# A change to a kernel

A Trainium2 kernel in raw Bass. Each change is traced through the code before it is run; then its result is given, and at the end why.

## The inputs

From the reference program:

~~~python
kernel_name = 'mk_xattn_seq_d1_seqx_r4_a8b0ba'
_drawn_inputs = setup_inputs
def setup_inputs(seed: int=0):
    np.random.seed(seed)
    _w = jnp.asarray
    def _rec_inputs():
        import jax
        import jax.numpy as jnp
        _rk = jax.random.key(seed)
        x = -0.0003929 + 0.9999 * jax.random.normal(jax.random.fold_in(_rk, 1), (1, 2048, 256), jnp.float32)
        _lenS = 2048 - jax.random.randint(jax.random.fold_in(_rk, 7), (1,), 0, max(1, 2048 // 4) + 1, jnp.int32)
        _lenS2 = 1601 - jax.random.randint(jax.random.fold_in(_rk, 8), (1,), 0, max(1, 1601 // 4) + 1, jnp.int32)
        _ctx_1024P = jax.random.normal(jax.random.fold_in(_rk, 11), (1, 16, 256), jnp.float32)
        _ctx_1024c = jax.random.dirichlet(jax.random.fold_in(_rk, 511), 0.3 * jnp.ones((16,), jnp.float32), (1, 1601))
        _ctx_1024t = jnp.einsum('bsk,bkd->bsd', _ctx_1024c, _ctx_1024P)
        _ctx_1024t = _ctx_1024t * jax.lax.rsqrt(jnp.mean(jnp.square(_ctx_1024t)) + 1e-12) * 0.953939
        ctx_1024 = 0.000227908 + 0.99994 * (_ctx_1024t + 0.3 * jax.random.normal(jax.random.fold_in(_rk, 611), (1, 1601, 256), jnp.float32))
        itok_BxS_0_255 = jax.random.randint(jax.random.fold_in(_rk, 12), (1, 2048), 0, 64, jnp.int32)
        return (x, ctx_1024, itok_BxS_0_255)
    x, ctx_1024, itok_BxS_0_255 = _rec_inputs()
    def _L0_xattn_setup():
        import jax, jax.numpy as jnp
        import numpy as np
        import math
        EPS_RMS = 1.1920929e-07
        EPS_DEN = 1e-06
        def rmsnorm(x, gamma):
            ms = jnp.mean(x * x, axis=-1, keepdims=True)
            return x * jax.lax.rsqrt(ms + EPS_RMS) * gamma
        key = jax.random.key(seed)
        ks = jax.random.split(key, 8)
        B, T, K, D = (4, 1024, 64, 256)
        x_tokens = jax.random.normal(ks[0], (B, T, D), dtype=jnp.float32)
        ctx = jax.random.normal(ks[1], (B, K, D), dtype=jnp.float32)
        idx = jnp.sort(jax.random.randint(ks[2], (B, T), 0, K), axis=-1)
        s = 1.0 / math.sqrt(D)
        Wq = jax.random.normal(ks[3], (D, D), dtype=jnp.float32) * s
        Wk = jax.random.normal(ks[4], (D, D), dtype=jnp.float32) * s
        Wv = jax.random.normal(ks[5], (D, D), dtype=jnp.float32) * s
        Wo = jax.random.normal(ks[6], (D, D), dtype=jnp.float32) * s
        return {'x_tokens': x_tokens, 'ctx': ctx, 'ctx_index_per_token': idx, 'gamma_q': jnp.ones((D,), jnp.float32), 'gamma_kv': jnp.ones((D,), jnp.float32), 'Wq': Wq, 'Wk': Wk, 'Wv': Wv, 'Wo': Wo}
    _L0_xattn_all = _L0_xattn_setup()
    _L0_xattn_in = {k: v for k, v in _L0_xattn_all.items() if k in ('gamma_q', 'gamma_kv', 'Wq', 'Wk', 'Wv', 'Wo')}
    del _L0_xattn_all
    return {'x': x, 'ctx_1024': ctx_1024, 'itok_BxS_0_255': itok_BxS_0_255, 'L0_xattn_gamma_q': _L0_xattn_in['gamma_q'], 'L0_xattn_gamma_kv': _L0_xattn_in['gamma_kv'], 'L0_xattn_Wq': _L0_xattn_in['Wq'], 'L0_xattn_Wk': _L0_xattn_in['Wk'], 'L0_xattn_Wv': _L0_xattn_in['Wv'], 'L0_xattn_Wo': _L0_xattn_in['Wo']}
def setup_inputs(seed=0):
    import zlib
    import numpy as np
    out = dict(_drawn_inputs(seed))
    spreads = {'L0_xattn_gamma_q': (1.0, 0.2), 'L0_xattn_gamma_kv': (1.0, 0.2)}
    factors = {}
    for name, (base, spread) in spreads.items():
        noise = np.random.default_rng([zlib.crc32(name.encode()), seed]).standard_normal(out[name].shape)
        drawn = base * np.exp(spread * noise) if base else spread * noise
        out[name] = jnp.asarray(drawn.astype(out[name].dtype))
    for name, factor in factors.items():
        out[name] = (out[name] * factor).astype(out[name].dtype)
    return out
~~~

## The kernel

This version passes the check below. Parts that the changes do not touch are left out, as marked.

~~~python
from contextlib import ExitStack
import numpy as np
import concourse.bass as bass
from concourse import mybir
F32 = mybir.dt.float32
F32R = mybir.dt.float32r
I32 = mybir.dt.int32
ALU = mybir.AluOpType
ACT = mybir.ActivationFunctionType
AX_X = mybir.AxisListType.X
P = 128
EPS_RMS = 1.1920929e-07
EPS_DEN = 1e-06
HEADS = 16
NEIGHBOURS = 3
KEYS = 1601
HALF = P // 2
BLOCKS = -(-(KEYS + 1) // HALF)
ALIAS = BLOCKS * HALF - 1
ROWS = BLOCKS * HALF + 2
def local_attention(nc, x, x_t, ctx, ctx_t, index_row, index_cols, gamma_q, gamma_kv, wq_t, wkv_t, wo_t, y):
    T, D = x.shape
    HD = D // HEADS
    C = D // P
    PAIR = 2 * P
    PAIRS = T // PAIR
    LAST = PAIRS - 1
    ND = NEIGHBOURS * D
    G = 2 * ND
    NH = 2 * NEIGHBOURS * HEADS
    BOUND = EPS_DEN * HD
    SQUARE_SCALE = (BOUND / D) ** 0.5
    with ExitStack() as stack:
        def sb(name, shape, dt=F32):
            return stack.enter_context(nc.sbuf_tensor(name, shape, dt))
        def sem(name):
            return stack.enter_context(nc.semaphore(name))
# ... lines 38 to 41 left out
        gkv = sb("gkv", [P, C])
# ... lines 43 to 52 left out
        cx = sb("cx", [P, NEIGHBOURS, D])
        cx_sq = sb("cx_sq", [P, D])
# ... lines 55 to 66 left out
        xt = sb("xt", [P, 2, C, PAIR])
        x_sq = sb("x_sq", [P, D])
        bound = sb("bound", [P, T // P])
        onehot = sb("onehot", [P, T], F32R)
        q = sb("q", [P, 2, 2, D])
        prod = sb("prod", [P, G])
        score = sb("score", [P, NH])
        weight = sb("weight", [P, NH])
        total = sb("total", [P, 2 * HEADS])
        total_b = sb("total_b", [P, 2 * HEADS])
        inverse = sb("inverse", [P, 2 * HEADS])
        weight_n = sb("weight_n", [P, NH])
        wv = sb("wv", [P, 2, G])
        part = sb("part", [P, 2, D])
        o = sb("o", [P, 2, 2, D])
        o_t = sb("o_t", [P, 2, C, PAIR])
        y_sb = sb("y_sb", [P, 2, 2, D])
        far_key = sb("far_key", [P, 1])
# ... lines 85 to 88 left out
        far_k = sb("far_k", [P, PAIRS, G])
        far_v = sb("far_v", [P, PAIRS, G])
        ps_k = stack.enter_context(nc.psum_tensor("ps_k", [P, G], F32))
        ps_v = stack.enter_context(nc.psum_tensor("ps_v", [P, G], F32))
        ps_qy = stack.enter_context(nc.psum_tensor("ps_qy", [P, 2, D], F32))
        ps_t = stack.enter_context(nc.psum_tensor("ps_t", [P, C, PAIR], F32))
        in_index_part = sem("in_index_part")
        in_cx = sem("in_cx")
        in_cx_t = sem("in_cx_t")
        in_index = sem("in_index")
        in_index_rest = sem("in_index_rest")
# ... lines 100 to 130 left out
        q_copied = sem("q_copied")
        bound_ready = sem("bound_ready")
        k_picked = sem("k_picked")
        v_picked = sem("v_picked")
        multiplied = sem("multiplied")
        scored = sem("scored")
        weighed = sem("weighed")
        totalled = sem("totalled")
        bounded = sem("bounded")
        inverted = sem("inverted")
        normalised = sem("normalised")
        v_weighed = sem("v_weighed")
        half_summed = sem("half_summed")
        summed = sem("summed")
# ... lines 145 to 147 left out
        y_copied = sem("y_copied")
# ... lines 149 to 162 left out
        far_rows_squared = sem("far_rows_squared")
# ... lines 164 to 176 left out
        far_k_joined = sem("far_k_joined")
        far_v_joined = sem("far_v_joined")
        near_steps = dict(tg=cx_tg_ready, squared=rows_squared, mean=mean_ready, root=root_ready,
                          root_inv=root_inv_ready, ratio=ratio_ready, root_2=root_2_ready, rescale=rescale_ready,
                          projected=projected, scaled=scaled_ready, rounded=rounded, table=table_ready)
        far_steps = dict(tg=far_cx_tg_ready, squared=far_rows_squared, mean=far_mean_ready, root=far_root_ready,
                         root_inv=far_root_inv_ready, ratio=far_ratio_ready, root_2=far_root_2_ready,
                         rescale=far_rescale_ready, projected=far_projected, scaled=far_scaled, rounded=far_rounded,
                         table=far_table_ready)
# ... lines 186 to 192 left out
        TABLE_STEPS = 2 * NEIGHBOURS
        FAR_LOADS = 3 * 16
        def reach(eng, semaphore, value):
            if not isinstance(value, int) or value > 0:
                eng.wait_ge(semaphore, value)
        BANK = 512
        last_t = ps_k[:, 0:D].rearrange("p (c t) -> p c t", c=C)
        last_y = [ps_k[:, BANK:BANK + D], ps_k[:, 2 * BANK:2 * BANK + D]]
        @block.sync
        def _(sp):
            sp.dma_start(index_part[:], index_cols).then_inc(in_index_part, 16)
            sp.dma_start(cx[0:HALF], ctx3[0:HALF]).then_inc(in_cx, 16)
            sp.dma_start(cx[HALF:P], ctx3[0:HALF]).then_inc(in_cx, 16)
            sp.dma_start(wkv[:, :, 0:D], wkv_t_tiles[:, :, 0:D]).then_inc(in_k, 16)
            sp.dma_start(wq[:], wq_t.rearrange("(c p) n -> p c n", p=P)).then_inc(in_q, 16)
            def load(p):
                if p >= 2:
                    sp.wait_ge(in_x[p % 2], 32 * (p // 2))
                    sp.wait_ge(q_ready, p - 1)
                sp.dma_start(xt[:, p % 2], x_t_tiles[:, :, p * PAIR:(p + 1) * PAIR]).then_inc(in_x[p % 2], 16)
                sp.dma_start(xs[:, 2 * p:2 * p + 2], x_tiles[:, 2 * p:2 * p + 2]).then_inc(in_x[p % 2], 16)
            def store(p):
                sp.wait_ge(finished, p + 1)
                sp.dma_start(y_tiles[:, 2 * p:2 * p + 2], xs[:, 2 * p:2 * p + 2]).then_inc(stored, 16)
            load(0)
            sp.dma_start(wkv[:, :, D:2 * D], wkv_t_tiles[:, :, D:2 * D]).then_inc(in_v, 16)
            load(1)
            sp.dma_start(index_all[:, PAIR:T], index_row[:, PAIR:T].broadcast_to([P, T - PAIR])).then_inc(in_index_rest, 16)
            sp.dma_start(wo[:], wo_t.rearrange("(c p) n -> p c n", p=P)).then_inc(in_o, 16)
            sp.wait_ge(beyond_ready, 1)
            is_beyond = sp.value_load(beyond[0:1, 0:1], min_val=0, max_val=1)
            with sp.If(is_beyond > 0):
                sp.wait_ge(in_cx, 32)
                sp.wait_ge(in_cx_t, 32)
                with sp.Fori(1, BLOCKS) as b:
                    sp.wait_ge(far_table_ready, (b - 1) * TABLE_STEPS + 1)
                    sp.dma_start(cx_t[:], ctx_t_tiles[:, :, bass.ds(b * HALF, HALF + 2)]).then_inc(far_in, 16)
                    sp.dma_start(cx[0:HALF], ctx3[bass.ds(b * HALF, HALF)]).then_inc(far_in, 16)
                    sp.dma_start(cx[HALF:P], ctx3[bass.ds(b * HALF, HALF)]).then_inc(far_in, 16)
                sp.wait_ge(far_table_ready, (BLOCKS - 1) * TABLE_STEPS + 1)
                sp.dma_start(cx_t[:], ctx_t_tiles[:, :, 0:HALF + 2]).then_inc(far_in, 16)
                sp.dma_start(cx[0:HALF], ctx3[0:HALF]).then_inc(far_in, 16)
                sp.dma_start(cx[HALF:P], ctx3[0:HALF]).then_inc(far_in, 16)
            for p in range(PAIRS):
                if p + 2 <= LAST:
                    load(p + 2)
                if p >= 1:
                    store(p - 1)
            for a in range(2):
                sp.wait_ge(last_finished, a + 1)
                n = 2 * LAST + a
                sp.dma_start(y_tiles[:, n], xs[:, n]).then_inc(stored, 16)
            sp.wait_ge(stored, 16 * (PAIRS + 1))
        @block.scalar
        def _(act):
            act.dma_start(cx_t[:], ctx_t_tiles[:, :, 0:HALF + 2]).then_inc(in_cx_t, 16)
            act.dma_start(gkv[:], gamma_kv).then_inc(in_cx_t, 16)
            act.dma_start(gq[:], gamma_q).then_inc(in_q, 16)
            act.dma_start(index_all[:, 0:PAIR], index_row[:, 0:PAIR].broadcast_to([P, PAIR])).then_inc(in_index, 16)
            def row_roots(arrived, count, steps, n):
                act.wait_ge(arrived, count)
                for j in range(NEIGHBOURS):
                    reach(act, steps["squared"], n * NEIGHBOURS + j)
                    nc.scalar.activation(cx_sq[:], cx[:, j], ACT.Square,
                                         accum_out=sums[:, j:j + 1]).then_inc(steps["squared"], 1)
                act.wait_ge(steps["mean"], n + 1)
                nc.scalar.activation(root[:], mean[:], ACT.Sqrt).then_inc(steps["root"], 1)
            def round_table(kv, steps, n):
                for j in range(NEIGHBOURS):
                    act.wait_ge(steps["scaled"], n * TABLE_STEPS + kv * NEIGHBOURS + j + 1)
                    nc.scalar.activation(table[:, kv, j * D:(j + 1) * D], scaled[:, kv, j * D:(j + 1) * D],
                                         ACT.Copy).then_inc(steps["rounded"], 1)
            act.wait_ge(beyond_ready, 1)
            is_beyond = act.value_load(beyond[0:1, 0:1], min_val=0, max_val=1)
            with act.If(is_beyond > 0):
                act.wait_ge(in_cx, 32)
                nc.scalar.activation(cx_sq[:, 0:1], cx[:, 0, 0:1], ACT.Square).then_inc(far_rows_squared, 1)
                with act.Fori(1, BLOCKS) as b:
                    row_roots(far_in, b * FAR_LOADS, far_steps, b - 1)
                    round_table(0, far_steps, b - 1)
                    round_table(1, far_steps, b - 1)
                act.wait_ge(far_in, BLOCKS * FAR_LOADS)
                act.wait_ge(far_rows_squared, 1 + (BLOCKS - 1) * NEIGHBOURS)
            row_roots(in_cx, 32, near_steps, 0)
            def squares(p):
                act.wait_ge(in_x[p % 2], 32 * (p // 2 + 1))
                for n in (2 * p, 2 * p + 1):
                    reach(act, bound_ready, n)
                    nc.scalar.activation(x_sq[:], xs[:, n], ACT.Square, scale=SQUARE_SCALE,
                                         accum_out=bound[:, n:n + 1]).then_inc(bound_ready, 1)
            def copy_q(p):
                act.wait_ge(q_ready, p + 1)
                reach(act, multiplied, p - 1)
                nc.scalar.activation(q[:, p % 2], ps_qy[:], ACT.Copy).then_inc(q_copied, 1)
            def copy_turned(p):
                act.wait_ge(turned, p + 1)
                reach(act, y_ready, p - 1)
                nc.scalar.activation(o_t[:, p % 2], ps_t[:], ACT.Copy).then_inc(turned_copied, 1)
            def copy_y(p):
                act.wait_ge(y_ready, p + 1)
                reach(act, finished, p - 1)
                nc.scalar.activation(y_sb[:, p % 2], ps_qy[:], ACT.Copy).then_inc(y_copied, 1)
            round_table(0, near_steps, 0)
            copy_q(0)
            squares(0)
            round_table(1, near_steps, 0)
            copy_q(1)
            squares(1)
            for p in range(PAIRS + 1):
                if p >= 2:
                    copy_y(p - 2)
                if 1 <= p <= LAST:
                    copy_turned(p - 1)
                if p + 2 <= LAST:
                    copy_q(p + 2)
                    squares(p + 2)
            act.wait_ge(last_turned, 1)
            nc.scalar.activation(o_t[:, LAST % 2, :, 0:P], ps_t[:, :, 0:P], ACT.Copy).then_inc(last_turned_copied[0], 1)
        @block.vector
        def _(dve):
            def scale_context(arrived, count, steps):
                dve.wait_ge(arrived, count)
                for c in range(C):
                    first = cx_t[:, c, 0:HALF]
                    around = bass.AP(tensor=first.tensor, offset=first.offset,
                                     ap=[first.ap[0], [1, NEIGHBOURS], [0, 2], [1, HALF]])
                    nc.vector.tensor_scalar(cx_tg[:, c], around, gkv[:, c:c + 1], None,
                                            ALU.mult).then_inc(steps["tg"], 1)
            def invert_norm(steps, n):
                dve.wait_ge(steps["squared"], (n + 1) * NEIGHBOURS + (steps is far_steps))
                nc.vector.tensor_scalar(mean[:], sums[:], 1.0 / D, EPS_RMS, ALU.mult, ALU.add).then_inc(steps["mean"], 1)
                dve.wait_ge(steps["root"], n + 1)
                nc.vector.reciprocal(root_inv[:], root[:]).then_inc(steps["root_inv"], 1)
                dve.wait_ge(steps["root_inv"], n + 1)
                nc.vector.tensor_tensor(ratio[:], mean[:], root_inv[:], ALU.mult).then_inc(steps["ratio"], 1)
                dve.wait_ge(steps["ratio"], n + 1)
                nc.vector.tensor_tensor(root_2[:], root[:], ratio[:], ALU.add).then_inc(steps["root_2"], 1)
                dve.wait_ge(steps["root_2"], n + 1)
                nc.vector.reciprocal(rescale[:], root_2[:]).then_inc(steps["rescale"], 1)
                dve.wait_ge(steps["rescale"], n + 1)
            def fill_table(kv, steps, n):
                ps = (ps_k, ps_v)[kv]
                first = n * TABLE_STEPS + kv * NEIGHBOURS
                for j in range(NEIGHBOURS):
                    dve.wait_ge(steps["projected"], n * 4 + kv * 2 + j // 2 + 1)
                    nc.vector.tensor_scalar(scaled[:, kv, j * D:(j + 1) * D], ps[:, j * D:(j + 1) * D],
                                            rescale[:, j:j + 1], 2.0, ALU.mult, ALU.mult).then_inc(steps["scaled"], 1)
                for j in range(NEIGHBOURS):
                    at = slice(j * D, (j + 1) * D)
                    dve.wait_ge(steps["rounded"], first + j + 1)
                    nc.vector.tensor_tensor(table[HALF:P, kv, at], scaled[HALF:P, kv, at],
                                            table[HALF:P, kv, at].bitcast(F32), ALU.subtract).then_inc(steps["table"], 1)
# ... lines 345 to 359 left out
            def find(first, end):
                nc.vector.tensor_scalar(onehot[:, first:end], index_all[:, first:end], key[:, 0:1], None,
                                        ALU.is_equal).then_inc(onehot_ready, 1)
            dve.wait_ge(beyond_ready, 1)
            is_beyond = dve.value_load(beyond[0:1, 0:1], min_val=0, max_val=1)
            with dve.If(is_beyond > 0):
# ... lines 366 to 374 left out
                with dve.Fori(1, BLOCKS) as b:
                    scale_context(far_in, b * FAR_LOADS, far_steps)
                    nc.vector.tensor_scalar(far_key[:], far_key[:], float(HALF), None, ALU.add).then_inc(far_key_ready, 1)
                    dve.wait_ge(far_key_ready, b + 1)
                    invert_norm(far_steps, b - 1)
                    fill_table(0, far_steps, b - 1)
                    fill_table(1, far_steps, b - 1)
                    with dve.Fori(0, PAIRS) as p:
                        pair_index = index_all[:, bass.ds(p * PAIR, PAIR)]
                        nc.vector.tensor_scalar(far_alias[:], pair_index, -1.0, ALIAS + 1.0, ALU.is_equal,
                                                ALU.mult).then_inc(far_alias_ready, 1)
                        dve.wait_ge(far_alias_ready, (b - 1) * PAIRS + p + 1)
                        nc.vector.scalar_tensor_tensor(out=far_index[:], in0=pair_index, scalar=KEYS + 1.0,
                                                       in1=far_alias[:], op0=ALU.min, op1=ALU.add).then_inc(far_index_ready, 1)
                        dve.wait_ge(far_index_ready, (b - 1) * PAIRS + p + 1)
                        nc.vector.tensor_scalar(far_onehot[:], far_index[:], far_key[:, 0:1], None,
                                                ALU.is_equal).then_inc(far_onehot_ready, 1)
                        dve.wait_ge(far_picked, (b - 1) * PAIRS + p + 1)
                        for far, ps in ((far_k, ps_k), (far_v, ps_v)):
                            at = far[:, bass.ds(p, 1)].rearrange("p a g -> p (a g)")
                            nc.vector.tensor_tensor(at, at, ps[:], ALU.add).then_inc(far_added, 1)
                dve.wait_ge(far_added, 1 + 2 * PAIRS * (BLOCKS - 1))
                dve.wait_ge(far_in, BLOCKS * FAR_LOADS)
            scale_context(in_cx_t, 32, near_steps)
            dve.wait_ge(in_q, 32)
            for c in range(C):
                nc.vector.tensor_scalar(wq[:, c], wq[:, c], gq[:, c:c + 1], None, ALU.mult).then_inc(wq_ready, 1)
            dve.wait_ge(in_index, 16)
            find(0, PAIR)
            invert_norm(near_steps, 0)
            fill_table(0, near_steps, 0)
            by_pair = "p (a j d) -> p a j d"
            def add_far(ps, far, p, before, count, done):
                with dve.If(is_beyond > 0):
                    dve.wait_ge(before, count)
                    nc.vector.tensor_tensor(ps[:], ps[:], far[:, p], ALU.add).then_inc(done, 1)
                    dve.wait_ge(done, p + 1)
            def score_keys(p):
                dve.wait_ge(k_picked, p + 1)
                dve.wait_ge(q_copied, p + 1)
                reach(dve, scored, p)
                add_far(ps_k, far_k, p, k_picked, p + 1, far_k_joined)
                nc.vector.tensor_tensor(prod[:].rearrange(by_pair, a=2, j=NEIGHBOURS),
                                        ps_k[:].rearrange(by_pair, a=2, j=NEIGHBOURS),
                                        q[:, p % 2].unsqueeze(2).to_broadcast([P, 2, NEIGHBOURS, D]),
                                        ALU.mult).then_inc(multiplied, 1)
                dve.wait_ge(multiplied, p + 1)
                reach(dve, weighed, p)
                nc.vector.tensor_reduce(score[:], prod[:].rearrange("p (n d) -> p n d", d=HD), AX_X,
                                        ALU.add).then_inc(scored, 1)
                dve.wait_ge(scored, p + 1)
                nc.vector.scalar_tensor_tensor(out=weight[:], in0=score[:], scalar=0.0, in1=score[:], op0=ALU.max,
                                               op1=ALU.mult).then_inc(weighed, 1)
                dve.wait_ge(weighed, p + 1)
                nc.vector.tensor_reduce(total[:].rearrange("p (a h) -> p a h", a=2),
                                        weight[:].rearrange("p (a j h) -> p a h j", a=2, j=NEIGHBOURS), AX_X,
                                        ALU.add).then_inc(totalled, 1)
                dve.wait_ge(totalled, p + 1)
                dve.wait_ge(bound_ready, 2 * p + 2)
                nc.vector.scalar_tensor_tensor(out=total_b[:].rearrange("p (a h) -> p a h", a=2),
                                               in0=bound[:, 2 * p:2 * p + 2].unsqueeze(2).to_broadcast([P, 2, HEADS]),
                                               scalar=BOUND * EPS_RMS,
                                               in1=total[:].rearrange("p (a h) -> p a h", a=2), op0=ALU.add,
                                               op1=ALU.max).then_inc(bounded, 1)
                dve.wait_ge(bounded, p + 1)
                nc.vector.reciprocal(inverse[:], total_b[:]).then_inc(inverted, 1)
                dve.wait_ge(inverted, p + 1)
                nc.vector.tensor_tensor(weight_n[:].rearrange("p (a j h) -> p a j h", a=2, j=NEIGHBOURS),
                                        weight[:].rearrange("p (a j h) -> p a j h", a=2, j=NEIGHBOURS),
                                        inverse[:].rearrange("p (a h) -> p a h", a=2).unsqueeze(2).to_broadcast([P, 2, NEIGHBOURS, HEADS]),
                                        ALU.mult).then_inc(normalised, 1)
            def weigh_values(p):
                dve.wait_ge(normalised, p + 1)
                dve.wait_ge(v_picked, p + 1)
                reach(dve, summed, p - 1)
                add_far(ps_v, far_v, p, v_picked, p + 1, far_v_joined)
                nc.vector.tensor_tensor(wv[:, p % 2].rearrange("p (n d) -> p n d", d=HD),
                                        ps_v[:].rearrange("p (n d) -> p n d", d=HD),
                                        weight_n[:].unsqueeze(2).to_broadcast([P, NH, HD]),
                                        ALU.mult).then_inc(v_weighed, 1)
            score_keys(0)
            fill_table(1, near_steps, 0)
            dve.wait_ge(in_index_rest, 16)
            find(PAIR, T)
            weigh_values(0)
            for p in range(1, PAIRS):
                score_keys(p)
                weigh_values(p)
            w = wv[:, LAST % 2].rearrange(by_pair, a=2, j=NEIGHBOURS)
            dve.wait_ge(v_weighed, PAIRS)
            dve.wait_ge(summed, LAST)
            dve.wait_ge(turned, LAST - 1)
            for a in range(2):
                nc.vector.tensor_tensor(part[:, a], w[:, a, 0], w[:, a, 1], ALU.add).then_inc(last_half_summed, 1)
                dve.wait_ge(last_half_summed, a + 1)
                nc.vector.tensor_tensor(o[:, LAST % 2, a], part[:, a], w[:, a, 2], ALU.add).then_inc(last_summed, 1)
            dve.wait_ge(last_turned, 2)
            nc.vector.tensor_copy(o_t[:, LAST % 2, :, P:PAIR], last_t[:]).then_inc(last_turned_copied[1], 1)
            for a in range(2):
                dve.wait_ge(last_y_ready, a + 1)
                n = 2 * LAST + a
                nc.vector.tensor_tensor(xs[:, n], xs[:, n], last_y[a], ALU.add).then_inc(last_finished, 1)
        @block.gpsimd
        def _(pool):
            nc.gpsimd.memset(ident[:], 0.0).then_inc(ident_zero, 1)
            nc.gpsimd.iota(key_int[:], [[0, 1]], base=0, channel_multiplier=1).then_inc(key_int_ready, 1)
            pool.wait_ge(ident_zero, 1)
            nc.gpsimd.affine_select(out=ident[:], in_=ident[:], compare_op=ALU.not_equal, fill=1.0, base=0,
                                    pattern=[[-1, P]], channel_multiplier=1).then_inc(ident_ready, 1)
            def sum_neighbours(p):
                pool.wait_ge(v_weighed, p + 1)
                reach(pool, summed, p)
                w = wv[:, p % 2].rearrange(by_pair_pool, a=2, j=NEIGHBOURS)
                nc.gpsimd.tensor_tensor(part[:], w[:, :, 0], w[:, :, 1], ALU.add).then_inc(half_summed, 1)
                pool.wait_ge(half_summed, p + 1)
                reach(pool, turned, p - 1)
                nc.gpsimd.tensor_tensor(o[:, p % 2], part[:], w[:, :, 2], ALU.add).then_inc(summed, 1)
            def add_x(p):
                pool.wait_ge(y_copied, p + 1)
                nc.gpsimd.tensor_tensor(xs[:, 2 * p:2 * p + 2], xs[:, 2 * p:2 * p + 2], y_sb[:, p % 2],
                                        ALU.add).then_inc(finished, 1)
            by_pair_pool = "p (a j d) -> p a j d"
            for p in range(PAIRS + 1):
                if 1 <= p <= LAST:
                    sum_neighbours(p - 1)
                if p >= 2:
                    add_x(p - 2)
        @block.tensor
        def _(pe):
            def project_context(kv, steps, n):
                ps = (ps_k, ps_v)[kv]
                pe.wait_ge(steps["tg"], (n + 1) * C)
                for j in range(NEIGHBOURS):
                    for c in range(C):
                        rows = cx_tg[:, c, j].rearrange("p a v -> p (a v)")
                        last = nc.tensor.matmul(ps[:, j * D:(j + 1) * D], rows, wkv[:, c, kv * D:(kv + 1) * D],
                                                start=c == 0, stop=c == C - 1)
                    if j > 0:
                        last.then_inc(steps["projected"], 1)
            def pick(ps, onehots, kv):
                for a in range(2):
                    at = a * ND
                    while at < (a + 1) * ND:
                        end = min((a + 1) * ND, (at // BANK + 1) * BANK)
                        last = nc.tensor.matmul(ps[:, at:end], onehots[:, a * P:(a + 1) * P],
                                                table[:, kv, at - a * ND:end - a * ND], start=True, stop=True)
                        at = end
                return last
            def project_q(p):
                pe.wait_ge(in_x[p % 2], 32 * (p // 2 + 1))
                if p == 0:
                    pe.wait_ge(wq_ready, C)
                reach(pe, q_copied, p)
                reach(pe, y_copied, p - 3)
                for a in range(2):
                    for c in range(C):
                        last = nc.tensor.matmul(ps_qy[:, a], xt[:, p % 2, c, a * P:(a + 1) * P], wq[:, c],
                                                start=c == 0, stop=c == C - 1)
                last.then_inc(q_ready, 1)
            def pick_keys(p):
                pe.wait_ge(onehot_ready, 1 if p == 0 else 2)
                reach(pe, multiplied, p)
                pick(ps_k, onehot[:, p * PAIR:(p + 1) * PAIR], 0).then_inc(k_picked, 1)
            def pick_values(p):
                reach(pe, v_weighed, p)
                pick(ps_v, onehot[:, p * PAIR:(p + 1) * PAIR], 1).then_inc(v_picked, 1)
            def turn(p):
                pe.wait_ge(summed, p + 1)
                reach(pe, turned_copied, p)
                for a in range(2):
                    for c in range(C):
                        last = nc.tensor.transpose(ps_t[:, c, a * P:(a + 1) * P], o[:, p % 2, a, c * P:(c + 1) * P], ident[:])
                last.then_inc(turned, 1)
            def project_out(p):
                pe.wait_ge(turned_copied, p + 1)
                pe.wait_ge(q_copied, min(p + 4, PAIRS))
                reach(pe, y_copied, p)
                if p == 0:
                    pe.wait_ge(in_o, 16)
                for a in range(2):
                    for c in range(C):
                        last = nc.tensor.matmul(ps_qy[:, a], o_t[:, p % 2, c, a * P:(a + 1) * P], wo[:, c],
                                                start=c == 0, stop=c == C - 1)
                last.then_inc(y_ready, 1)
# ... lines 559 to 564 left out
            with pe.If(is_beyond > 0):
                pe.wait_ge(in_v, 16)
                with pe.Fori(1, BLOCKS) as b:
                    pe.wait_ge(far_added, (b - 1) * (2 * PAIRS) + 1)
                    project_context(0, far_steps, b - 1)
                    project_context(1, far_steps, b - 1)
                    with pe.Fori(0, PAIRS) as p:
                        pe.wait_ge(far_table_ready, b * TABLE_STEPS + 1)
                        pe.wait_ge(far_onehot_ready, (b - 1) * PAIRS + p + 1)
                        pe.wait_ge(far_added, ((b - 1) * PAIRS + p) * 2 + 1)
                        pick(ps_k, far_onehot, 0)
                        pick(ps_v, far_onehot, 1).then_inc(far_picked, 1)
                pe.wait_ge(far_added, 1 + 2 * PAIRS * (BLOCKS - 1))
            project_context(0, near_steps, 0)
            project_q(0)
            pe.wait_ge(table_ready, NEIGHBOURS)
            pick_keys(0)
            pe.wait_ge(in_v, 16)
            project_context(1, near_steps, 0)
            project_q(1)
            pe.wait_ge(table_ready, TABLE_STEPS)
            pick_values(0)
            for p in range(PAIRS):
                if p >= 2:
                    project_out(p - 2)
                if p + 1 <= LAST:
                    pick_keys(p + 1)
                if 1 <= p <= LAST:
                    turn(p - 1)
                if p + 2 <= LAST:
                    project_q(p + 2)
                if p + 1 <= LAST:
                    pick_values(p + 1)
            project_out(LAST - 1)
            pe.wait_ge(turned_copied, LAST)
            pe.wait_ge(multiplied, PAIRS)
            for a in range(2):
                pe.wait_ge(last_summed, a + 1)
                for c in range(C):
                    to = ps_t[:, c, 0:P] if a == 0 else last_t[:, c]
                    last = nc.tensor.transpose(to, o[:, LAST % 2, a, c * P:(c + 1) * P], ident[:])
                last.then_inc(last_turned, 1)
# ... lines 607 to 612 left out
def kernel(x, ctx_1024, itok_BxS_0_255, L0_xattn_gamma_q, L0_xattn_gamma_kv, L0_xattn_Wq, L0_xattn_Wk, L0_xattn_Wv,
# ... lines 614 to 636 left out
    args = {n: nc.dram_tensor(n, a.shape, mybir.dt.from_np(a.dtype), kind="ExternalInput").ap()
            for n, a in arrays.items()}
    y = nc.dram_tensor("y", x[0].shape, F32, kind="ExternalOutput").ap()
# ... lines 640 to 643 left out
~~~

## The check

Each version is built for the chip and then run in the instruction-level simulator with its race detector on. The run must end, and the outputs must be finite and agree with the reference within bounds. A version can fail by a data race, a semaphore race, a deadlock, NaN or inf, wrong values, a read of memory that it has not written, or a refusal by the build. The simulator fills memory that was never written with NaN and refuses most reads of bytes that still belong to an earlier tile.

## Change 1, to the kernel above

~~~diff
--- before.py
+++ after.py
@@ -70,12 +70,13 @@
         onehot = sb("onehot", [P, T], F32R)
         q = sb("q", [P, 2, 2, D])
         prod = sb("prod", [P, G])
-        score = sb("score", [P, NH])
+        score = sb("score", [P, 2, NH])
+        positive = sb("positive", [P, NH])
         weight = sb("weight", [P, NH])
         total = sb("total", [P, 2 * HEADS])
         total_b = sb("total_b", [P, 2 * HEADS])
         inverse = sb("inverse", [P, 2 * HEADS])
-        weight_n = sb("weight_n", [P, NH])
+        weight_n = sb("weight_n", [P, 2, NH])
         wv = sb("wv", [P, 2, G])
         part = sb("part", [P, 2, D])
         o = sb("o", [P, 2, 2, D])
@@ -134,6 +135,7 @@
         v_picked = sem("v_picked")
         multiplied = sem("multiplied")
         scored = sem("scored")
+        clipped = sem("clipped")
         weighed = sem("weighed")
         totalled = sem("totalled")
         bounded = sem("bounded")
@@ -196,8 +198,10 @@
             if not isinstance(value, int) or value > 0:
                 eng.wait_ge(semaphore, value)
         BANK = 512
-        last_t = ps_k[:, 0:D].rearrange("p (c t) -> p c t", c=C)
-        last_y = [ps_k[:, BANK:BANK + D], ps_k[:, 2 * BANK:2 * BANK + D]]
+        last_t = ps_v[:, 0:D].rearrange("p (c t) -> p c t", c=C)
+        last_y = [ps_v[:, BANK:BANK + D], ps_v[:, 2 * BANK:2 * BANK + D]]
+        def values_bank(p):
+            return ps_k if p == LAST else ps_v
         @block.sync
         def _(sp):
             sp.dma_start(index_part[:], index_cols).then_inc(in_index_part, 16)
@@ -233,11 +237,10 @@
                 sp.dma_start(cx_t[:], ctx_t_tiles[:, :, 0:HALF + 2]).then_inc(far_in, 16)
                 sp.dma_start(cx[0:HALF], ctx3[0:HALF]).then_inc(far_in, 16)
                 sp.dma_start(cx[HALF:P], ctx3[0:HALF]).then_inc(far_in, 16)
-            for p in range(PAIRS):
-                if p + 2 <= LAST:
-                    load(p + 2)
-                if p >= 1:
-                    store(p - 1)
+            for p in range(2, PAIRS):
+                load(p)
+            for p in range(LAST):
+                store(p)
             for a in range(2):
                 sp.wait_ge(last_finished, a + 1)
                 n = 2 * LAST + a
@@ -292,17 +295,26 @@
                 act.wait_ge(y_ready, p + 1)
                 reach(act, finished, p - 1)
                 nc.scalar.activation(y_sb[:, p % 2], ps_qy[:], ACT.Copy).then_inc(y_copied, 1)
+            def weigh(p):
+                act.wait_ge(scored, 2 * p + 2)
+                reach(act, weighed, p)
+                nc.scalar.activation(positive[:], score[:, p % 2], ACT.Relu).then_inc(clipped, 1)
+                act.wait_ge(clipped, p + 1)
+                reach(act, normalised, p)
+                nc.scalar.activation(weight[:], positive[:], ACT.Square).then_inc(weighed, 1)
             round_table(0, near_steps, 0)
             copy_q(0)
             squares(0)
             round_table(1, near_steps, 0)
             copy_q(1)
             squares(1)
-            for p in range(PAIRS + 1):
-                if p >= 2:
-                    copy_y(p - 2)
-                if 1 <= p <= LAST:
-                    copy_turned(p - 1)
+            for p in range(PAIRS + 3):
+                if 1 <= p <= PAIRS:
+                    weigh(p - 1)
+                if p >= 4:
+                    copy_y(p - 4)
+                if 3 <= p <= LAST + 2:
+                    copy_turned(p - 3)
                 if p + 2 <= LAST:
                     copy_q(p + 2)
                     squares(p + 2)
@@ -404,31 +416,37 @@
             invert_norm(near_steps, 0)
             fill_table(0, near_steps, 0)
             by_pair = "p (a j d) -> p a j d"
-            def add_far(ps, far, p, before, count, done):
+            def join_far(p):
                 with dve.If(is_beyond > 0):
-                    dve.wait_ge(before, count)
-                    nc.vector.tensor_tensor(ps[:], ps[:], far[:, p], ALU.add).then_inc(done, 1)
-                    dve.wait_ge(done, p + 1)
-            def score_keys(p):
+                    if p <= LAST:
+                        dve.wait_ge(k_picked, p + 1)
+                        nc.vector.tensor_tensor(ps_k[:], ps_k[:], far_k[:, p], ALU.add).then_inc(far_k_joined, 1)
+                        dve.wait_ge(far_k_joined, p + 1)
+                    if p >= 2:
+                        dve.wait_ge(v_picked, p - 1)
+                        ps = values_bank(p - 2)
+                        nc.vector.tensor_tensor(ps[:], ps[:], far_v[:, p - 2], ALU.add).then_inc(far_v_joined, 1)
+                        dve.wait_ge(far_v_joined, p - 1)
+            def multiply_keys(p):
                 dve.wait_ge(k_picked, p + 1)
                 dve.wait_ge(q_copied, p + 1)
-                reach(dve, scored, p)
-                add_far(ps_k, far_k, p, k_picked, p + 1, far_k_joined)
+                reach(dve, scored, 2 * p)
                 nc.vector.tensor_tensor(prod[:].rearrange(by_pair, a=2, j=NEIGHBOURS),
                                         ps_k[:].rearrange(by_pair, a=2, j=NEIGHBOURS),
                                         q[:, p % 2].unsqueeze(2).to_broadcast([P, 2, NEIGHBOURS, D]),
                                         ALU.mult).then_inc(multiplied, 1)
+            def sum_heads(p, a):
                 dve.wait_ge(multiplied, p + 1)
-                reach(dve, weighed, p)
-                nc.vector.tensor_reduce(score[:], prod[:].rearrange("p (n d) -> p n d", d=HD), AX_X,
+                reach(dve, clipped, p - 1)
+                nc.vector.tensor_reduce(score[:, p % 2, a * NH // 2:(a + 1) * NH // 2],
+                                        prod[:, a * ND:(a + 1) * ND].rearrange("p (n d) -> p n d", d=HD), AX_X,
                                         ALU.add).then_inc(scored, 1)
-                dve.wait_ge(scored, p + 1)
-                nc.vector.scalar_tensor_tensor(out=weight[:], in0=score[:], scalar=0.0, in1=score[:], op0=ALU.max,
-                                               op1=ALU.mult).then_inc(weighed, 1)
+            def sum_weights(p):
                 dve.wait_ge(weighed, p + 1)
                 nc.vector.tensor_reduce(total[:].rearrange("p (a h) -> p a h", a=2),
                                         weight[:].rearrange("p (a j h) -> p a h j", a=2, j=NEIGHBOURS), AX_X,
                                         ALU.add).then_inc(totalled, 1)
+            def bound_total(p):
                 dve.wait_ge(totalled, p + 1)
                 dve.wait_ge(bound_ready, 2 * p + 2)
                 nc.vector.scalar_tensor_tensor(out=total_b[:].rearrange("p (a h) -> p a h", a=2),
@@ -436,35 +454,60 @@
                                                scalar=BOUND * EPS_RMS,
                                                in1=total[:].rearrange("p (a h) -> p a h", a=2), op0=ALU.add,
                                                op1=ALU.max).then_inc(bounded, 1)
+            def invert_total(p):
                 dve.wait_ge(bounded, p + 1)
                 nc.vector.reciprocal(inverse[:], total_b[:]).then_inc(inverted, 1)
+            def normalise(p):
                 dve.wait_ge(inverted, p + 1)
-                nc.vector.tensor_tensor(weight_n[:].rearrange("p (a j h) -> p a j h", a=2, j=NEIGHBOURS),
+                reach(dve, v_weighed, 2 * p - 2)
+                nc.vector.tensor_tensor(weight_n[:, p % 2].rearrange("p (a j h) -> p a j h", a=2, j=NEIGHBOURS),
                                         weight[:].rearrange("p (a j h) -> p a j h", a=2, j=NEIGHBOURS),
                                         inverse[:].rearrange("p (a h) -> p a h", a=2).unsqueeze(2).to_broadcast([P, 2, NEIGHBOURS, HEADS]),
                                         ALU.mult).then_inc(normalised, 1)
-            def weigh_values(p):
+            def weigh_values(p, a):
                 dve.wait_ge(normalised, p + 1)
                 dve.wait_ge(v_picked, p + 1)
                 reach(dve, summed, p - 1)
-                add_far(ps_v, far_v, p, v_picked, p + 1, far_v_joined)
-                nc.vector.tensor_tensor(wv[:, p % 2].rearrange("p (n d) -> p n d", d=HD),
-                                        ps_v[:].rearrange("p (n d) -> p n d", d=HD),
-                                        weight_n[:].unsqueeze(2).to_broadcast([P, NH, HD]),
+                nc.vector.tensor_tensor(wv[:, p % 2, a * ND:(a + 1) * ND].rearrange("p (n d) -> p n d", d=HD),
+                                        values_bank(p)[:, a * ND:(a + 1) * ND].rearrange("p (n d) -> p n d", d=HD),
+                                        weight_n[:, p % 2, a * NH // 2:(a + 1) * NH // 2].unsqueeze(2).to_broadcast([P, NH // 2, HD]),
                                         ALU.mult).then_inc(v_weighed, 1)
-            score_keys(0)
-            fill_table(1, near_steps, 0)
-            dve.wait_ge(in_index_rest, 16)
-            find(PAIR, T)
-            weigh_values(0)
-            for p in range(1, PAIRS):
-                score_keys(p)
-                weigh_values(p)
+            for p in range(PAIRS):
+                join_far(p)
+                multiply_keys(p)
+                sum_heads(p, 0)
+                if p >= 1:
+                    sum_weights(p - 1)
+                sum_heads(p, 1)
+                if p == 0:
+                    fill_table(1, near_steps, 0)
+                    dve.wait_ge(in_index_rest, 16)
+                    find(PAIR, T)
+                if p >= 1:
+                    bound_total(p - 1)
+                if p >= 2:
+                    weigh_values(p - 2, 0)
+                if p >= 1:
+                    invert_total(p - 1)
+                if p >= 2:
+                    weigh_values(p - 2, 1)
+                if p >= 1:
+                    normalise(p - 1)
+            join_far(LAST + 1)
+            weigh_values(LAST - 1, 0)
+            sum_weights(LAST)
+            weigh_values(LAST - 1, 1)
+            bound_total(LAST)
+            invert_total(LAST)
+            normalise(LAST)
+            join_far(LAST + 2)
+            weigh_values(LAST, 0)
+            weigh_values(LAST, 1)
             w = wv[:, LAST % 2].rearrange(by_pair, a=2, j=NEIGHBOURS)
-            dve.wait_ge(v_weighed, PAIRS)
             dve.wait_ge(summed, LAST)
             dve.wait_ge(turned, LAST - 1)
             for a in range(2):
+                dve.wait_ge(v_weighed, 2 * LAST + a + 1)
                 nc.vector.tensor_tensor(part[:, a], w[:, a, 0], w[:, a, 1], ALU.add).then_inc(last_half_summed, 1)
                 dve.wait_ge(last_half_summed, a + 1)
                 nc.vector.tensor_tensor(o[:, LAST % 2, a], part[:, a], w[:, a, 2], ALU.add).then_inc(last_summed, 1)
@@ -482,7 +525,7 @@
             nc.gpsimd.affine_select(out=ident[:], in_=ident[:], compare_op=ALU.not_equal, fill=1.0, base=0,
                                     pattern=[[-1, P]], channel_multiplier=1).then_inc(ident_ready, 1)
             def sum_neighbours(p):
-                pool.wait_ge(v_weighed, p + 1)
+                pool.wait_ge(v_weighed, 2 * p + 2)
                 reach(pool, summed, p)
                 w = wv[:, p % 2].rearrange(by_pair_pool, a=2, j=NEIGHBOURS)
                 nc.gpsimd.tensor_tensor(part[:], w[:, :, 0], w[:, :, 1], ALU.add).then_inc(half_summed, 1)
@@ -494,9 +537,9 @@
                 nc.gpsimd.tensor_tensor(xs[:, 2 * p:2 * p + 2], xs[:, 2 * p:2 * p + 2], y_sb[:, p % 2],
                                         ALU.add).then_inc(finished, 1)
             by_pair_pool = "p (a j d) -> p a j d"
-            for p in range(PAIRS + 1):
-                if 1 <= p <= LAST:
-                    sum_neighbours(p - 1)
+            for p in range(LAST + 2):
+                if p < LAST:
+                    sum_neighbours(p)
                 if p >= 2:
                     add_x(p - 2)
         @block.tensor
@@ -525,7 +568,7 @@
                 if p == 0:
                     pe.wait_ge(wq_ready, C)
                 reach(pe, q_copied, p)
-                reach(pe, y_copied, p - 3)
+                reach(pe, y_copied, p - 5)
                 for a in range(2):
                     for c in range(C):
                         last = nc.tensor.matmul(ps_qy[:, a], xt[:, p % 2, c, a * P:(a + 1) * P], wq[:, c],
@@ -536,8 +579,11 @@
                 reach(pe, multiplied, p)
                 pick(ps_k, onehot[:, p * PAIR:(p + 1) * PAIR], 0).then_inc(k_picked, 1)
             def pick_values(p):
-                reach(pe, v_weighed, p)
-                pick(ps_v, onehot[:, p * PAIR:(p + 1) * PAIR], 1).then_inc(v_picked, 1)
+                if p == LAST:
+                    pe.wait_ge(multiplied, PAIRS)
+                else:
+                    reach(pe, v_weighed, 2 * p)
+                pick(values_bank(p), onehot[:, p * PAIR:(p + 1) * PAIR], 1).then_inc(v_picked, 1)
             def turn(p):
                 pe.wait_ge(summed, p + 1)
                 reach(pe, turned_copied, p)
@@ -547,7 +593,7 @@
                 last.then_inc(turned, 1)
             def project_out(p):
                 pe.wait_ge(turned_copied, p + 1)
-                pe.wait_ge(q_copied, min(p + 4, PAIRS))
+                pe.wait_ge(q_copied, min(p + 6, PAIRS))
                 reach(pe, y_copied, p)
                 if p == 0:
                     pe.wait_ge(in_o, 16)
@@ -585,19 +631,24 @@
             pe.wait_ge(table_ready, TABLE_STEPS)
             pick_values(0)
             for p in range(PAIRS):
-                if p >= 2:
-                    project_out(p - 2)
+                if p >= 4:
+                    project_out(p - 4)
                 if p + 1 <= LAST:
                     pick_keys(p + 1)
-                if 1 <= p <= LAST:
-                    turn(p - 1)
+                if p >= 3:
+                    turn(p - 3)
                 if p + 2 <= LAST:
                     project_q(p + 2)
-                if p + 1 <= LAST:
-                    pick_values(p + 1)
+                if p == LAST:
+                    pick_values(LAST)
+                if p >= 2:
+                    pick_values(p - 1)
+            for p in (LAST - 3, LAST - 2):
+                project_out(p)
+                turn(p + 1)
             project_out(LAST - 1)
             pe.wait_ge(turned_copied, LAST)
-            pe.wait_ge(multiplied, PAIRS)
+            pe.wait_ge(v_weighed, 2 * LAST)
             for a in range(2):
                 pe.wait_ge(last_summed, a + 1)
                 for c in range(C):
~~~

### Trace

1. The diff in order.
- `score` becomes `[P, 2, NH]`, `positive` is new, `weight_n` becomes `[P, 2, NH]`.
- Semaphore `clipped` is new.
- `last_t` and `last_y` move from `ps_k` to `ps_v`; `values_bank(p)` gives `ps_k` for the last pair.
- SP issues all loads, then the stores.
- ACT gains `weigh`; its loop runs to `PAIRS + 3`, with `copy_y(p - 4)` and `copy_turned(p - 3)`.
- DVE: `add_far` becomes `join_far`; scoring is cut into pieces, `scored` and `v_weighed` count two per pair, and `weigh_values` lags two pairs.
- Pool: the `v_weighed` threshold changes, as do the guard and argument of `sum_neighbours` in the loop.
- PE: the thresholds of `project_q`, `pick_values` and `project_out` change, as do the loop order and the tail wait.

2. Constants: T = 2048, D = 256, so PAIRS = 8, LAST = 7, ND = 768, G = 1536, NH = 96. `ps_k` and `ps_v` take three banks each, `ps_qy` and `ps_t` one each: 8 banks, unchanged. SBUF grows by three times 384 B per partition; the total cannot be formed from the printed lines, and the growth is small.

3. New ACT operands. Relu reads `score[:, p % 2]` and writes `positive`, and Square writes `weight`, all fp32 in SBUF. Sources are written first: `act.wait_ge(scored, 2 * p + 2)` needs both `sum_heads` pieces and `act.wait_ge(clipped, p + 1)` covers `positive`. max(s,0)·s equals relu(s) squared. Legal and equal in value.

4. Can a slot be overwritten under a reader?
- `score` slot p%2: `reach(dve, clipped, p - 1)` means that Relu of pair p-2 is done.
- `positive`: Relu of p waits `weighed` at p.
- `weight`: Square of p waits `normalised` at p, and `sum_weights(p-1)` precedes that on data through `totalled`, `bounded` and `inverted`.
- `prod`: `reach(dve, scored, 2 * p)`.
- `inverse`: in trip p, `weigh_values(p - 2, 0)` waits `normalised` at p-1 before `invert_total(p - 1)` writes.
- `weight_n`: `v_weighed` at 2p-2 covers pair p-2.
- `total` and `total_b`: the `bounded` and `inverted` waits of the previous pair precede them.

All are ordered.

5. Deadlock walk, first trips. PE prelude: q0, keys 0, q1, values 0 (`v_picked` = 1). PE p=0: keys 1 (`multiplied` 1), q2. DVE p=0 multiplies, sums to `scored` = 2, fills the value table and finds the rest. ACT p=0: `copy_q(2)` needs `q_ready` 3 and `multiplied` 1, both reachable. ACT p=1: `weigh(0)` needs `scored` 2. DVE p=1 `sum_weights(0)` then gets `weighed` 1. PE p=1: keys 2, q3, and no values. PE p=2: keys 3, q4, `pick_values(1)` on `v_weighed` 2, supplied by DVE p=2.

6. Middle trip, p=4. PE `project_out(0)` needs `turned_copied` 1 (ACT p=3, after turn(0) in PE p=3) and `q_copied` 6 (ACT p=3, `copy_q(5)`). Then keys 5, turn(1) on `summed` 2, and q6 on `y_copied` 1, supplied by ACT p=4 `copy_y(0)`. ACT p=4 first runs `weigh(3)`: `scored` 8 and `normalised` 3 both come from DVE p=3. Pool reaches sum(4) only after `add_x(1)`, which needs `y_copied` 2 from ACT p=5; sum(4) is first needed by turn(4) in PE p=7. No cycle.

7. `ps_qy`: does a projection overwrite an unread one? `project_q(6)` follows `project_out(0)` and waits `y_copied` 1; `project_q(7)` waits 2; `project_out(2)` waits `q_copied` min(8, 8). Closed. `load(7)` waits `q_ready` 6, from PE p=3, and no load depends on a store.

8. PE at p = 7, the last trip: `project_out(3)`, `turn(4)`, then
`if p == LAST: pick_values(LAST)` followed by `if p >= 2: pick_values(p - 1)`.
The order is therefore values 7, then values 6. The counts on `v_picked`: prelude pair 0 gives 1; p=2 pair 1 gives 2; p=3 gives 3; p=4 gives 4; p=5 gives 5; p=6 pair 5 gives 6. At p=7, pair 7 (into `ps_k`) gives 7, and pair 6 (into `ps_v`) gives 8.

9. What does the reader of pair 6 wait for? `weigh_values(6, 0)` executes `dve.wait_ge(v_picked, p + 1)`, which is `v_picked` >= 7. That count is met by `pick_values(7)`, whose matmuls wrote `ps_k`. The read is `values_bank(6)`, which is `ps_v`. Pair 6's matmuls into `ps_v` signal only count 8.

10. Is there another edge from `pick_values(6)` to that read? The remaining waits are `normalised` 7, incremented by DVE itself, and `summed` 5, from Pool's sum(4), which needs `v_weighed` 10. `normalised` 7 rests on ACT's `weigh(6)`, which needs `scored` 14 and `normalised` 6. None follows `pick_values(6)`. `join_far(LAST + 1)` runs only when `is_beyond` holds, and it also waits `v_picked` at p-1 = 7, the same count. No edge exists.

11. Can the two overlap? `pick_values(6)` starts once `v_weighed` is 12, after `weigh_values(5, 1)`. DVE's next instruction is `normalise(6)`, then the read of `ps_v`. So PE writes `ps_v` in the same period as DVE reads it. The Trainium skill's PSUM page says that a TensorE write and a VectorE read in one bank and quadrant at once raise `PSUM_COLLISION` and give wrong data. If the read wins outright, it takes pair 5's picks instead. In any case the accesses are unordered.

12. Is it a semaphore race instead? All `v_picked` increments come from PE matmuls, and the skill's TensorE page states that matmuls complete in program order. Count 7 is always the same increment, so the wait is deterministic but guards the wrong buffer.

13. Remaining tail. `weigh_values(7, *)` waits `v_picked` 8 and reads `ps_k`; pair 7's matmuls completed earlier, so this is ordered. `pick_values(7)` itself waits `multiplied` 8, so `ps_k` was free. The PE tail waits `v_weighed` 14 before it writes `last_t` in `ps_v`, and both pair 6 readers have signalled by then. Before that wait PE runs `project_out(4)`, `turn(5)`, `project_out(5)`, `turn(6)`, `project_out(6)`, matched by ACT trips 7 to 10: `weigh(7)`, `copy_turned(6)` at p=9, `copy_y(6)` at p=10. Pool ends with `add_x(6)`, giving `finished` 7, the last value `store` needs. The tail drains.

14. Weighing: no hang, operand or value fault precedes the last trip. The swapped picks against `v_picked >= 7` leave PE's write and DVE's read of `ps_v` unordered on every schedule and on either branch of `is_beyond`. Wrong values for pair 6 could follow, but the race detector should report the access first. The forecast is a data race on `ps_v`.

Verdict before the run: it fails with a data race (chance of passing: 3 in 100).

### Result

The version failed with a data race.

~~~text
PsumBankConflict: PSUM bank conflict (core 0): DVE READ(ps_v) and the earlier PE WRITE(ps_v) both use PSUM bank 3, partitions 0-31, and nothing orders them: the earlier instruction is PE instruction #142 and engine DVE is only synchronized with PE instructions through #141.
Prior Instruction I-1264 :  PE Matmult wait:S[v_weighed]>=12 out=[dt.float32@ps_v_set:[[1536, 128], [1, 512]]] in=[dt.float32r@table_set+768:[[1536, 128], [1, 512]], dt.float32r@onehot_set+1536:[[2048, 128], [1, 128]]] start_tensor_calc=True stop_tensor_calc=True tile_size=(128, 128) tile_position=(0, 0) 
Current Instruction I-867 : DVE TensorTensor wait:S[summed]>=5 out=[dt.float32@wv_set:[[3072, 128], [1, 768]]] in=[dt.float32@ps_v_set:[[1536, 128], [1, 768]], dt.float32@weight_n_set:[[192, 128], [1, 48], [0, 16]]] op=AluOpType.mult  update:S[v_weighed]++1
~~~

## Trying a fix

Steps 8 to 11 found this fault: PE's write behind `v_weighed` >= 12 is pair 6's pick, issued after `pick_values(LAST)`, while DVE's `ps_v` read passes on `v_picked` >= 7. Pair 6 must take count 7, so the two picks swap order.

~~~diff
--- before.py
+++ after.py
@@ -640,8 +640,8 @@
                 if p + 2 <= LAST:
                     project_q(p + 2)
+                if p >= 2:
+                    pick_values(p - 1)
                 if p == LAST:
                     pick_values(LAST)
-                if p >= 2:
-                    pick_values(p - 1)
             for p in (LAST - 3, LAST - 2):
                 project_out(p)
~~~

After the swap count 7 follows pair 6's matmuls into `ps_v` and count 8 follows pair 7's into `ps_k`, which is what `weigh_values` and `join_far` assume. The new risk is that `pick_values(LAST)` now stands behind `v_weighed` 12, but DVE reaches 12 on counts PE has already supplied, so no cycle forms. The tail after the picks has not run yet, and its left-out projection lines could hide a second fault; the printed waits look complete. Chance of passing: 92 in 100.

The patched version passed the check.

The run confirms that the two picks in pair order pass in the simulator; the patched version was not run on a chip. The patch cures the fault. It gives up one overlap: pair 7's picks now also stand behind `v_weighed` >= 12. "The tail after the picks has not run yet" is more than the message shows. No printed line raises `last_y_ready` or writes `last_y`, so the left-out lines must do both; no step traces them, and only the run vouches for them. Drawn indices stay below 64, so `join_far`'s branch was likely not exercised.

## Why change 1 failed

The deciding rule is in the code and the message: a counting wait covers only the increments up to its threshold, here those issued before pair 6's. In the starting kernel the picks were issued in pair order, so count p + 1 always meant pair p, and all of them wrote `ps_v`.

The kernel could fail on a chip too, since nothing keeps the write and the read apart: the Trainium skill's PSUM page says that a TensorE write and a VectorE read in one bank and quadrant at once raise `PSUM_COLLISION` and mostly return wrong data. A read that comes first takes pair 5's values.

The trace in hindsight. The forecast was right. Steps 8, 9 and 10 decided it and hold: the `v_picked` counts, their match to the wait, and the absence of another edge. The result also bears out step 12, a data race and not a semaphore race. The pass of the patched version supports the walks of steps 5 to 7 and 13 in the simulator: the lagged schedule drains once the two picks are in pair order.

To carry over. When a change reorders producers that share one counting semaphore, or gives one of them another buffer, list the increments in issue order for every trip that the change touches, and check that no reader's threshold can be met before the producer of the buffer it reads has signalled.
